# A change to a kernel

A Trainium2 kernel in raw Bass. Each change is traced through the code before it is run; then its result is given, and at the end why.

## The inputs

The reference program's inputs, by name, type and shape:

~~~text
L0_attn_x: float32 [32, 256, 128]
L0_attn_W_in: float32 [128, 256]
L0_attn_b_in: float32 [256]
L0_attn_basis_real: float32 [256, 8]
L0_attn_basis_imag: float32 [256, 8]
L0_attn_ln_w: float32 [16]
L0_attn_ln_b: float32 [16]
L0_attn_theta: float32 [8]
L0_attn_omega: float32 [8]
L0_attn_sigma: float32 [8]
L0_attn_W_sp: float32 [8, 256]
L0_attn_b_sp: float32 [256]
L0_attn_W_g: float32 [256, 256]
L0_attn_b_g: float32 [256]
L0_attn_W_out: float32 [256, 128]
L0_attn_b_out: float32 [128]
L0_attn_norm_w: float32 [128]
L0_attn_norm_b: float32 [128]
L0_ffn_Wq: float32 [128, 128]
L0_ffn_Wk: float32 [128, 128]
L0_ffn_Wv: float32 [128, 128]
L0_ffn_Wo: float32 [128, 128]
L0_ffn_g1: float32 [128]
L0_ffn_b1: float32 [128]
L0_ffn_g2: float32 [128]
L0_ffn_b2: float32 [128]
L0_ffn_Wg: float32 [128, 8]
L0_ffn_W1: float32 [8, 128, 64]
L0_ffn_W2: float32 [8, 64, 128]
~~~

## The kernel

This version passes the check below. Parts that the changes do not touch are left out, as marked.

~~~python
from contextlib import ExitStack
import concourse.bass as bass
from concourse import mybir
F32 = mybir.dt.float32
BF16 = mybir.dt.bfloat16
U32 = mybir.dt.uint32
ALU = mybir.AluOpType
ACT = mybir.ActivationFunctionType
AX_X = mybir.AxisListType.X
EPS = 1e-5
P = 128
HEADS = 16
GROUP = 4
GROUPS = HEADS // GROUP
TERMS = ((0, 0), (0, 1), (1, 0), (0, 2), (2, 0), (1, 1))
PART_ROW = 32
SHIFT_ROW = PART_ROW + 8 * len(TERMS)
STACK_ROWS = SHIFT_ROW + 2
UNROLL = 4
P_RING = 8
GATE_COLS = 96
class Batch:
    def __init__(self, turn, offset):
        self.turn, self.offset = turn, offset
    def ago(self, n):
        return Batch(self.turn, self.offset - n)
    def past(self, n):
        return self.turn is not None or self.offset >= n
    def turnof(self, n):
        return self.offset % n
    def index(self):
        return self.offset if self.turn is None else self.turn * UNROLL + self.offset
class Count:
    def __init__(self, sem, per, every=1):
        self.sem, self.per, self.every = sem, per, every
    def at(self, b, n=None):
        value = self.per * (b.offset // self.every) + (self.per if n is None else n)
        assert value > 0
        if b.turn is None:
            return value
        return b.turn * (self.per * (UNROLL // self.every)) + value
def build(nc, x, W_in, b_in, W_sp_bias, W_g, b_g, W_out, b_out, norm_w, norm_b,
          Wq, Wk, Wv, Wo, g1, b1, g2, b2, Wgate, W1, W2, out):
    B, T, D = x.shape
    TT = T // P
    DIN = W_in.shape[1]
    FB = DIN // P
    DK = D // HEADS
    E, _, EH = W1.shape
    HB = E * EH // P
    EPB = P // EH
    N = T
    assert D == P and TT == 2 and DIN == 2 * P and DK == 8 and EPB == 2 and E == 8
    SCALE = float(DK) ** -0.5
    with ExitStack() as ctx:
        def sb(name, shape, dt=F32):
            return ctx.enter_context(nc.sbuf_tensor(name, shape, dt))
        def bank(name):
            return ctx.enter_context(nc.psum_tensor(name, [P, 512], F32))
        def sem(name):
            return ctx.enter_context(nc.semaphore(name))
        def count(name, per, every=1):
            if every == 1:
                return Count(sem(name), per)
            return [Count(sem(f"{name}{k}"), per, every) for k in range(every)]
        ident = sb("ident", [P, P])
        minus_half = sb("minus_half", [P, 2 * TT])
        iota_e = sb("iota_e", [P, E])
        w_in = sb("w_in", [P, DIN])
        w_inT = sb("w_inT", [P, FB, P])
        w_g = sb("w_g", [P, FB, DIN])
        b_in_c = sb("b_in_c", [P, FB])
        b_g_c = sb("b_g_c", [P, FB])
        b_sp_c = sb("b_sp_c", [P, FB])
        w_z = sb("w_z", [P, DIN])
        b_z = sb("b_z", [P, FB])
        b_z_half = sb("b_z_half", [P, FB])
        w_out = sb("w_out", [P, FB, D])
        w_outs = sb("w_outs", [P, FB, D])
        b_out_r = sb("b_out_r", [P, D])
        norm_w_r = sb("norm_w_r", [P, D])
        norm_b_r = sb("norm_b_r", [P, D])
        w_qkv = sb("w_qkv", [P, 3, D])
        w_qkvs = sb("w_qkvs", [P, 3, D])
        w_o = sb("w_o", [P, D])
        g1_c = sb("g1_c", [P, 1])
        b1_c = sb("b1_c", [P, 1])
        g2_c = sb("g2_c", [P, 1])
        b2_c = sb("b2_c", [P, 1])
        b_qk = sb("b_qk", [P, 2])
        b_v = sb("b_v", [P, 1])
        ones = sb("ones", [P, P])
        b_v_wide = sb("b_v_wide", [P, P])
        b2_wide = sb("b2_wide", [P, P])
        c_row = sb("c_row", [P, D])
        w_gate = sb("w_gate", [P, E])
        w_gates = sb("w_gates", [P, GATE_COLS])
        b_gate_r = sb("b_gate_r", [P, E])
        w_1 = sb("w_1", [P, E, EH])
        w_1s = sb("w_1s", [P, E * EH])
        b_1 = sb("b_1", [P, HB])
        w_2 = sb("w_2", [P, HB, D])
        xin = sb("xin", [P, 2, TT, D])
# ... lines 104 to 107 left out
        L = sb("L", [P, 2, TT, D])
        Lb = sb("Lb", [P, TT, D])
        xb = sb("xb", [P, 2, TT, D])
        LT = sb("LT", [P, N])
# ... lines 112 to 121 left out
        x1 = sb("x1", [P, 2, TT, D])
        x1_kept = sb("x1_kept", [P, 4, TT, D])
        stats3 = sb("stats3", [P, TT, 6])
        mv3 = sb("mv3", [P, 2, TT, 2])
        ve3 = sb("ve3", [P, 2, TT])
        rstd3 = sb("rstd3", [P, 2, 2, TT])
        n3 = sb("n3", [P, TT, D])
        L3 = sb("L3", [P, TT, D])
# ... lines 130 to 162 left out
        mix_w = sb("mix_w", [P, TT, E])
# ... lines 164 to 167 left out
        ob = sb("ob", [P, TT, D])
        mix_dram = nc.dram_tensor("mix_dram", [E, N], F32, kind="Internal").ap()
        bank_s = [bank(f"bank_s{k}") for k in range(2)]
        bank_m = [bank(f"bank_m{k}") for k in range(2)]
        bank_o = bank("bank_o")
        bank_a = bank("bank_a")
        bank_c = bank("bank_c")
        bank_d = bank("bank_d")
        carrier = sem("carrier")
        s_load = sem("s_load")
        s_const = sem("s_const")
        s_zero = sem("s_zero")
        s_set = sem("s_set")
        s_fold_v = sem("s_fold_v")
        s_fold_p = sem("s_fold_p")
        x_in = count("x_in", 16, 2)
# ... lines 184 to 187 left out
        L_ok = count("L_ok", TT)
        Lb_ok = count("Lb_ok", 1)
        xb_ok = count("xb_ok", 1)
# ... lines 191 to 207 left out
        rstd3_ok = count("rstd3_ok", 1)
        n3_ok = count("n3_ok", TT)
        L3_ok = count("L3_ok", TT)
        kept = count("kept", 1)
        L3c_ok = count("L3c_ok", 1)
# ... lines 213 to 259 left out
        mw_ok = count("mw_ok", 1)
        mwT_up = count("mwT_up", 1)
        mwT_ok = count("mwT_ok", 1)
# ... lines 263 to 265 left out
        h_ok = count("h_ok", HB)
        hw_ok = count("hw_ok", 1)
        y_up = count("y_up", 1)
        ob_ok = count("ob_ok", 1)
        o_out = count("o_out", 16)
        FIRST, LOOP0 = -4, 4
        TURNS = (B - 4 - LOOP0) // UNROLL
        AFTER = LOOP0 + UNROLL * TURNS
        LAST = B + 3
        def slots(eng, slot):
            def batches(s, turn=None):
                def at(ahead):
                    b = s + ahead
                    return Batch(turn, b) if turn is not None or 0 <= b < B else None
                return at
            for s in range(FIRST, LOOP0):
                slot(batches(s))
            with eng.Fori(0, TURNS) as turn:
                for u in range(UNROLL):
                    slot(batches(LOOP0 + u, turn))
            for s in range(AFTER, LAST):
                slot(batches(s))
        def carry(eng, b):
            if b.turn is not None:
                eng.sem_inc(carrier, 1)
        block = ctx.enter_context(nc.Block())
        @block.sync
        def _(eng):
            def row(v):
                return v.rearrange("(o n) -> o n", o=1).broadcast_to([P, v.shape[0]])
            def cols(v):
                return v.rearrange("(c p) -> p c", p=P)
            loads = [
                (w_in[:, :], W_in), (w_g[:, :, :], W_g.rearrange("(j p) n -> p j n", p=P)),
                (b_in_c[:, :], cols(b_in)), (b_g_c[:, :], cols(b_g)), (b_sp_c[:, :], cols(W_sp_bias)),
                (w_out[:, :, :], W_out.rearrange("(j p) n -> p j n", p=P)),
                (b_out_r[:, :], row(b_out)), (norm_w_r[:, :], row(norm_w)), (norm_b_r[:, :], row(norm_b)),
                (w_qkv[:, 0, :], Wq), (w_qkv[:, 1, :], Wk), (w_qkv[:, 2, :], Wv), (w_o[:, :], Wo),
                (g1_c[:, :], cols(g1)), (b1_c[:, :], cols(b1)), (g2_c[:, :], cols(g2)), (b2_c[:, :], cols(b2)),
                (w_gate[:, :], Wgate), (w_1[:, :, :], W1.rearrange("e d h -> d e h")),
                (w_2[:, :, :], W2.rearrange("(j o) h d -> (o h) j d", o=EPB)),
            ]
            for to, of in loads:
                eng.dma_start(to, of, allow_slow_non_contiguous=True).then_inc(s_load, 16)
            assert len(loads) == LOADS
            def slot(at):
# ... lines 312 to 315 left out
                if b:
                    k = b.turnof(2)
                    if b.past(2):
                        eng.wait_ge(xb_ok.sem, xb_ok.at(b.ago(2)))
                        carry(eng, b)
                        eng.wait_ge(L_ok.sem, L_ok.at(b.ago(2)))
                        carry(eng, b)
                    eng.dma_start(xin[:, k, :, :], x[b.index(), :, :].rearrange("(t p) d -> p t d", p=P))\
                       .then_inc(x_in[k].sem, 16)
# ... lines 325 to 330 left out
                if b:
# ... lines 332 to 343 left out
                    for o in range(EPB):
                        eng.dma_start(mix_wide[o * EH:(o + 1) * EH, :, :],
                                      src[o:o + 1, :, :].broadcast_to([EH, HB, N])).then_inc(mw_wide.sem, 16)
                b = at(0)
                if b:
# ... lines 349 to 365 left out
                b = at(-3)
                if b:
                    eng.wait_ge(ob_ok.sem, ob_ok.at(b))
                    carry(eng, b)
                    eng.dma_start(out[b.index(), :, :].rearrange("(t p) d -> p t d", p=P), ob[:, :, :])\
                       .then_inc(o_out.sem, 16)
            def stack_up(b, part):
                for t, pair in enumerate(TERMS):
                    for which, stack in enumerate((q_stack[b.turnof(4)], k_stack[b.turnof(4)])):
                        if pair[which] == part:
                            row = PART_ROW + DK * t
                            eng.dma_start(stack[row:row + DK, :, :], parts[:, part, which, :])\
                               .then_inc(stacked[b.turnof(2)].sem, 16)
            def shift(b, half):
                k4, k2 = b.turnof(4), b.turnof(2)
                eng.wait_ge(mlo_ok.sem, mlo_ok.at(b, half + 1))
                carry(eng, b)
                eng.wait_ge(mhi_ok.sem, mhi_ok.at(b, half + 1))
                carry(eng, b)
                if b.past(4):
                    eng.wait_ge(s_up.sem, s_up.at(b.ago(4)))
                    carry(eng, b)
                hs = slice(half * (HEADS // 2), (half + 1) * (HEADS // 2))
                eng.dma_start(q_stack[k4][SHIFT_ROW:SHIFT_ROW + 1, hs, :], max_hi[:, half, :])\
                   .then_inc(shift_in[half][k2].sem, 16)
                eng.dma_start(q_stack[k4][SHIFT_ROW + 1:SHIFT_ROW + 2, hs, :], max_lo[:, half, :])\
                   .then_inc(shift_in[half][k2].sem, 16)
            slots(eng, slot)
            eng.wait_ge(o_out.sem, o_out.at(Batch(None, B - 1)))
        @block.gpsimd
        def _(eng):
            eng.memset(ident[:, :], 0.0).then_inc(s_zero, 1)
            eng.wait_ge(s_zero, 1)
            eng.affine_select(out=ident[:, :], in_=ident[:, :], compare_op=ALU.not_equal, fill=1.0, base=0,
# ... lines 400 to 415 left out
            eng.wait_ge(s_load, 16 * LOADS)
            def wide(v):
                return v[:, :].rearrange("p (o d) -> p o d", o=1).broadcast_to([P, TT, D])
            def slot(at):
# ... lines 420 to 482 left out
                if b:
# ... lines 484 to 488 left out
                    eng.tensor_tensor(rstd3[:, k, :, :].rearrange("p k t -> p (k t)"),
                                      ve3[:, :, :].rearrange("p k t -> p (k t)"), minus_half[:, 0:2 * TT],
                                      ALU.pow).then_inc(rstd3_ok.sem, 1)
                b = at(2)
                if b:
                    k4 = b.turnof(4)
# ... lines 495 to 499 left out
                    eng.wait_ge(L3_ok.sem, L3_ok.at(b))
                    if b.past(4):
                        eng.wait_ge(x2_ok.sem, x2_ok.at(b.ago(4)))
                    eng.tensor_tensor(L3c[:, k4, :, :], L3[:, :, :], wide(c_row), ALU.add).then_inc(L3c_ok.sem, 1)
                b = at(-1)
                if b:
# ... lines 506 to 518 left out
        def _(eng):
            eng.wait_ge(s_fold_v, FOLD_V)
            def slot(at):
                for h in range(HEADS):
# ... lines 523 to 562 left out
                    if b and h == 12:
                        eng.wait_ge(nT_up.sem, nT_up.at(b))
                        if b.past(1):
                            eng.wait_ge(qk_up.sem, qk_up.at(b.ago(1)))
                            eng.wait_ge(v_up.sem, v_up.at(b.ago(1)))
                        eng.activation(nT[:, :], bank_a[:, 0:N], ACT.Copy).then_inc(nT_ok.sem, 1)
                    if b and h == 14:
                        eng.wait_ge(qk_up.sem, qk_up.at(b))
                        if b.past(1):
# ... lines 572 to 582 left out
                    if b and h in (5, 7):
# ... lines 584 to 587 left out
                        for j in (j0, j0 + 1):
                            eng.activation(hid[:, j, :], bank_d[:, (j - j0) * N:(j - j0 + 1) * N], ACT.Relu,
                                           bias=b_1[:, j:j + 1]).then_inc(h_ok.sem, 1)
                    if b and h == 13:
                        eng.wait_ge(mwT_up.sem, mwT_up.at(b))
                        if b.past(1):
                            eng.wait_ge(mw_out.sem, mw_out.at(b.ago(1)))
                        eng.activation(mix_wT[:, :], bank_d[0:E, 0:N], ACT.Copy).then_inc(mwT_ok.sem, 1)
                    b = at(0)
                    if b:
# ... lines 598 to 619 left out
                    if b and h == 7:
# ... lines 621 to 624 left out
            def max_high(b, half):
                eng.wait_ge(mT_up.sem, mT_up.at(b, half + 1))
                if b.past(1):
                    eng.wait_ge(shift_in[half][b.turnof(2) ^ 1].sem, shift_in[half][b.turnof(2) ^ 1].at(b.ago(1)))
                eng.activation(max_hi[:, half, :], bank_c[0:HEADS // 2, 0:N], ACT.Copy).then_inc(mhi_ok.sem, 1)
            def turn_copy(b, u):
                eng.wait_ge(pv_up.sem, pv_up.at(b, 2 * u + 2))
                if b.past(1):
                    eng.wait_ge(tok_up.sem, tok_up.at(b.ago(1)))
                eng.activation(oT[:, 2 * u:2 * u + 2, :], bank_o[:, :], ACT.Copy).then_inc(oT_ok.sem, 1)
            slots(eng, slot)
        @block.vector
        def _(eng):
            steps = [0]
            def folded(ins):
                steps[0] += 1
                ins.then_inc(s_fold_v, 1)
# ... lines 642 to 646 left out
            eng.wait_ge(s_load, 16 * LOADS)
            eng.wait_ge(s_const, 4)
            for j in range(FB):
                folded(eng.tensor_scalar(w_outs[:, j, :], w_out[:, j, :], b_sp_c[:, j:j + 1], None, ALU.mult))
            for w in range(3):
                to = w_qkvs[:, w, :]
                of = w_qkv[:, w, :]
                if w < 2:
                    of = of.rearrange("p (h d) -> p d h", d=DK)
                    to = to.rearrange("p (d h) -> p d h", d=DK)
                folded(eng.tensor_scalar(to, of, g1_c[:, 0:1], SCALE if w == 0 else 1.0, ALU.mult, ALU.mult))
            folded(eng.tensor_scalar(w_1s[:, :], w_1[:, :, :].rearrange("p e h -> p (e h)"), g2_c[:, 0:1], None,
                                     ALU.mult))
            folded(eng.memset(w_gates[:, E:GATE_COLS], 0.0))
            folded(eng.tensor_scalar(w_gates[:, 0:E], w_gate[:, :], g2_c[:, 0:1], None, ALU.mult))
            folded(eng.tensor_scalar(b2_wide[:, :], ones[:, :], b2_c[:, 0:1], None, ALU.mult))
            for w in range(2):
                folded(eng.tensor_scalar(x1[:, 0, w, :].rearrange("p (d h) -> p d h", d=DK),
                                         w_qkv[:, w, :].rearrange("p (h d) -> p d h", d=DK), 1.0, None, ALU.mult))
            assert steps[0] == FOLD_READY
            eng.wait_ge(s_fold_p, 1)
            folded(eng.tensor_copy(w_inT[:, :, :].rearrange("p j n -> p (j n)"), bank_a[:, 0:DIN]))
            eng.wait_ge(s_fold_p, 2)
            folded(eng.tensor_copy(b_v[:, :], bank_d[:, 0:1]))
            eng.wait_ge(s_fold_v, steps[0])
            folded(eng.tensor_scalar(b_v_wide[:, :], ones[:, :], b_v[:, 0:1], None, ALU.mult))
            assert steps[0] == FOLD_V_WIDE
            folded(eng.tensor_tensor(b_z[:, :], bank_c[:, 0:FB], b_g_c[:, :], ALU.add))
            folded(eng.tensor_scalar(b_qk[:, 0:1], bank_c[:, FB:FB + 1], SCALE, None, ALU.mult))
            folded(eng.tensor_copy(b_qk[:, 1:2], bank_c[:, FB + 1:FB + 2]))
            folded(eng.tensor_copy(b_1[:, :], bank_c[:, FB + 2:FB + 2 + HB]))
            eng.wait_ge(s_fold_v, steps[0])
            folded(eng.tensor_scalar(b_z_half[:, :], b_z[:, :], 0.5, None, ALU.mult))
            eng.wait_ge(s_fold_p, 3)
            folded(eng.tensor_copy(w_z[:, :], bank_a[:, 0:DIN]))
            folded(eng.tensor_copy(c_row[:, :], bank_s[0][:, 0:D]))
            folded(eng.tensor_copy(b_gate_r[:, :], bank_s[0][:, D:D + E]))
            assert steps[0] == FOLD_V
            eng.wait_ge(s_fold_v, FOLD_V)
            def stats(src, st, st_ok, mv, ok, b):
                for t in range(TT):
                    eng.bn_stats(st[:, t, :], src[:, t, :]).then_inc(st_ok.sem, 1)
                for t in range(TT):
                    eng.wait_ge(st_ok.sem, st_ok.at(b, t + 1))
                    carry(eng, b)
                    eng.bn_aggr(mv[:, t, :], st[:, t, :]).then_inc(ok.sem, 1)
            def centred(to, src, mv, rs, ok, b):
                for t in range(TT):
                    eng.tensor_scalar(to[:, t, :], src[:, t, :], mv[:, t, 0:1], rs[:, t:t + 1],
                                      ALU.subtract, ALU.mult).then_inc(ok.sem, 1)
            def epsilon(ve, mv, ok, mv_ok, read, b):
                if b.past(1):
                    eng.wait_ge(read.sem, read.at(b.ago(1)))
                eng.wait_ge(mv_ok.sem, mv_ok.at(b))
                eng.tensor_scalar(ve[:, :], mv[:, :, 1], EPS, None, ALU.add).then_inc(ok.sem, 1)
            def slot(at):
                for h in range(HEADS):
# ... lines 704 to 752 left out
                    if b and h == 9:
                        eng.wait_ge(y_up.sem, y_up.at(b))
                        eng.wait_ge(x12_ok.sem, x12_ok.at(b))
                        if b.past(1):
                            eng.wait_ge(o_out.sem, o_out.at(b.ago(1)))
                        eng.tensor_tensor(ob[:, :, :].rearrange("p t d -> p (t d)"), bank_d[:, 0:TT * D],
                                          x12[:, b.turnof(4), :, :].rearrange("p t d -> p (t d)"), ALU.add)\
# ... lines 760 to 770 left out
                    if b:
# ... lines 772 to 775 left out
                        eng.tensor_reduce(neg_max[:, b.turnof(2), :, h],
                                          bank_m[h % 2][:, :].rearrange("p (t n) -> p t n", t=TT), AX_X, ALU.max,
                                          negate=True).then_inc(m_ok.sem, 1)
                    b = at(4)
                    if b:
                        k = b.turnof(2)
                        if h == 0:
                            eng.wait_ge(x_in[k].sem, x_in[k].at(b))
                            if b.past(1):
                                eng.wait_ge(ve1_ok.sem, ve1_ok.at(b.ago(1)))
# ... lines 786 to 795 left out
                    if b:
# ... lines 797 to 822 left out
                        if h == 9:
                            eng.wait_ge(rstd3_ok.sem, rstd3_ok.at(b))
                            if b.past(1):
                                eng.wait_ge(nT_up.sem, nT_up.at(b.ago(1)))
                            centred(n3, x1[:, k], mv3[:, k], rstd3[:, k, 1], n3_ok, b)
                    b = at(2)
                    if b and h == 5:
                        k = b.turnof(2)
                        eng.wait_ge(rstd3_ok.sem, rstd3_ok.at(b))
                        if b.past(1):
                            eng.wait_ge(L3c_ok.sem, L3c_ok.at(b.ago(1)))
                        centred(L3, x1[:, k], mv3[:, k], rstd3[:, k, 0], L3_ok, b)
# ... lines 835 to 849 left out
                    if b:
# ... lines 851 to 864 left out
                        if h == 7:
# ... lines 866 to 869 left out
                        if h == 8:
                            eng.wait_ge(eg_ok.sem, eg_ok.at(b))
                            eng.tensor_scalar(denom[:, :], e_gap[:, :], 1.0, None, ALU.add).then_inc(den_ok.sem, 1)
                            eng.wait_ge(den_ok.sem, den_ok.at(b))
                            eng.reciprocal(prob2[:, 0, :], denom[:, :]).then_inc(p1_ok.sem, 1)
                        if h == 9:
# ... lines 876 to 878 left out
                        if h == 10:
                            eng.wait_ge(atf_ok.sem, atf_ok.at(b))
                            eng.wait_ge(p2_ok.sem, p2_ok.at(b))
                            if b.past(1):
                                eng.wait_ge(mw_ok.sem, mw_ok.at(b.ago(1)))
                            for t in range(TT):
                                for n in range(2):
# ... lines 886 to 888 left out
                        if h == 11:
                            eng.wait_ge(pick_ok.sem, pick_ok.at(b))
                            if b.past(1):
                                eng.wait_ge(mwT_up.sem, mwT_up.at(b.ago(1)))
                            eng.tensor_tensor(mix_w[:, :, :], pick[:, 0, :, :], pick[:, 1, :, :], ALU.add)\
                               .then_inc(mw_ok.sem, 1)
            def max_low(b, half):
                eng.wait_ge(mhi_ok.sem, mhi_ok.at(b, half + 1))
                if b.past(1):
                    eng.wait_ge(shift_in[half][b.turnof(2) ^ 1].sem, shift_in[half][b.turnof(2) ^ 1].at(b.ago(1)))
                eng.tensor_tensor(max_lo[:, half, :], bank_c[0:HEADS // 2, 0:N], max_hi[:, half, :],
                                  ALU.subtract).then_inc(mlo_ok.sem, 1)
            slots(eng, slot)
        @block.tensor
        def _(eng):
            eng.wait_ge(s_load, 16 * LOADS)
            eng.wait_ge(s_const, 4)
            for j in range(FB):
                ins = eng.transpose(bank_a[:, j * P:(j + 1) * P], w_in[:, j * P:(j + 1) * P], ident[:, :])
            ins.then_inc(s_fold_p, 1)
            eng.wait_ge(s_fold_v, FOLD_READY)
            ins = eng.matmul(bank_d[:, 0:1], w_qkv[:, 2, :], b1_c[:, 0:1], start=True, stop=True)
# ... lines 911 to 914 left out
            for w in range(2):
                ins = eng.matmul(bank_c[:, FB + w:FB + w + 1], x1[:, 0, w, :], b1_c[:, 0:1], start=True, stop=True)
            for j in range(HB):
                ins = eng.matmul(bank_c[:, FB + 2 + j:FB + 3 + j],
                                 w_1[:, :, :].rearrange("p e h -> p (e h)")[:, j * P:(j + 1) * P],
                                 b2_c[:, 0:1], start=True, stop=True)
            ins.then_inc(s_fold_p, 1)
            eng.wait_ge(s_fold_v, FOLD_V_WIDE)
            for j in range(FB):
                ins = eng.matmul(bank_a[:, 0:DIN], w_inT[:, j, :], w_g[:, j, :], start=(j == 0), stop=(j == FB - 1))
            ins = eng.matmul(bank_s[0][:, 0:D], b_v_wide[:, :], w_o[:, :], start=True, stop=True)
            ins = eng.matmul(bank_s[0][:, D:D + E], b2_wide[:, :], w_gate[:, :], start=True, stop=True)
            ins.then_inc(s_fold_p, 1)
            eng.wait_ge(s_fold_v, FOLD_V)
            def slot(at):
                for h in range(HEADS):
# ... lines 931 to 1001 left out
                    if b:
                        k = b.turnof(2)
                        if h == 3:
                            eng.wait_ge(L_ok.sem, L_ok.at(b))
                            LT_free(b, at)
                            for t in range(TT):
# ... lines 1008 to 1047 left out
                    if b:
                        k = b.turnof(2)
                        if h == 0:
                            eng.wait_ge(n4_ok.sem, n4_ok.at(b))
                            if b.past(1):
                                eng.wait_ge(mwT_ok.sem, mwT_ok.at(b.ago(1)))
                            for t in range(TT):
                                ins = eng.transpose(bank_d[:, t * P:(t + 1) * P], n4[:, t, :], ident[:, :])
# ... lines 1056 to 1075 left out
                    b = at(-3)
                    if b and h == 8:
                        eng.wait_ge(hw_ok.sem, hw_ok.at(b))
                        if at(-2):
                            eng.wait_ge(h_ok.sem, h_ok.at(b.ago(-1)))
                        else:
                            eng.wait_ge(mwT_ok.sem, mwT_ok.at(b))
# ... lines 1083 to 1087 left out
                    b = at(-2)
                    if b:
                        if h == 12:
                            eng.wait_ge(mw_ok.sem, mw_ok.at(b))
                            if b.past(1):
                                eng.wait_ge(ob_ok.sem, ob_ok.at(b.ago(1)))
                            else:
                                eng.wait_ge(h_ok.sem, h_ok.at(b))
                            for t in range(TT):
                                ins = eng.transpose(bank_d[0:E, t * P:(t + 1) * P], mix_w[:, t, :], ident[:, :])
                            ins.then_inc(mwT_up.sem, 1)
            def LT_free(b, at):
                if b.past(2):
                    eng.wait_ge(v_ok.sem, v_ok.at(b.ago(2)))
                elif b.past(1):
                    eng.wait_ge(r_ok.sem, r_ok.at(b.ago(1)))
# ... lines 1104 to 1134 left out
LOADS = 20
FOLD_READY = 11
FOLD_V_WIDE = 14
FOLD_V = 22
VECTOR_SETS = (0, 1)
POOL_SETS = (2, 3)
SET_VECTOR = len(VECTOR_SETS)
SET_POOL = 3 + len(POOL_SETS)
_INS = ["L0_attn_x", "L0_attn_W_in", "L0_attn_b_in", "L0_attn_b_sp", "L0_attn_W_g", "L0_attn_b_g", "L0_attn_W_out",
        "L0_attn_b_out", "L0_attn_norm_w", "L0_attn_norm_b", "L0_ffn_Wq", "L0_ffn_Wk", "L0_ffn_Wv", "L0_ffn_Wo",
        "L0_ffn_g1", "L0_ffn_b1", "L0_ffn_g2", "L0_ffn_b2", "L0_ffn_Wg", "L0_ffn_W1", "L0_ffn_W2"]
def kernel(**inputs):
# ... lines 1147 to 1152 left out
    for name in _INS:
        v = _np.ascontiguousarray(inputs[name])
        arrays[f"in_{name}_dram"] = v
        args.append(nc.dram_tensor(f"in_{name}_dram", v.shape, _mybir.dt.from_np(v.dtype), kind="ExternalInput").ap())
    shape = inputs["L0_attn_x"].shape
    args.append(nc.dram_tensor("out_0_dram", shape, _mybir.dt.float32, kind="ExternalOutput").ap())
# ... lines 1159 to 1162 left out
~~~

## The check

Each version is built for the chip and then run in the instruction-level simulator with its race detector on. The run must end, and the outputs must be finite and agree with the reference within bounds. A version can fail by a data race, a semaphore race, a deadlock, NaN or inf, wrong values, a read of memory that it has not written, or a refusal by the build. The simulator fills memory that was never written with NaN and refuses most reads of bytes that still belong to an earlier tile.

## Change 1, to the kernel above

~~~diff
--- before.py
+++ after.py
@@ -174,6 +174,7 @@
         bank_c = bank("bank_c")
         bank_d = bank("bank_d")
         carrier = sem("carrier")
+        s_load_mix = sem("s_load_mix")
         s_load = sem("s_load")
         s_const = sem("s_const")
         s_zero = sem("s_zero")
@@ -295,33 +296,13 @@
                 return v.rearrange("(o n) -> o n", o=1).broadcast_to([P, v.shape[0]])
             def cols(v):
                 return v.rearrange("(c p) -> p c", p=P)
-            loads = [
-                (w_in[:, :], W_in), (w_g[:, :, :], W_g.rearrange("(j p) n -> p j n", p=P)),
-                (b_in_c[:, :], cols(b_in)), (b_g_c[:, :], cols(b_g)), (b_sp_c[:, :], cols(W_sp_bias)),
-                (w_out[:, :, :], W_out.rearrange("(j p) n -> p j n", p=P)),
-                (b_out_r[:, :], row(b_out)), (norm_w_r[:, :], row(norm_w)), (norm_b_r[:, :], row(norm_b)),
-                (w_qkv[:, 0, :], Wq), (w_qkv[:, 1, :], Wk), (w_qkv[:, 2, :], Wv), (w_o[:, :], Wo),
-                (g1_c[:, :], cols(g1)), (b1_c[:, :], cols(b1)), (g2_c[:, :], cols(g2)), (b2_c[:, :], cols(b2)),
-                (w_gate[:, :], Wgate), (w_1[:, :, :], W1.rearrange("e d h -> d e h")),
-                (w_2[:, :, :], W2.rearrange("(j o) h d -> (o h) j d", o=EPB)),
-            ]
-            for to, of in loads:
-                eng.dma_start(to, of, allow_slow_non_contiguous=True).then_inc(s_load, 16)
-            assert len(loads) == LOADS
             def slot(at):
                 b = at(0)
                 if b:
                     shift(b, 0)
                 b = at(4)
-                if b:
-                    k = b.turnof(2)
-                    if b.past(2):
-                        eng.wait_ge(xb_ok.sem, xb_ok.at(b.ago(2)))
-                        carry(eng, b)
-                        eng.wait_ge(L_ok.sem, L_ok.at(b.ago(2)))
-                        carry(eng, b)
-                    eng.dma_start(xin[:, k, :, :], x[b.index(), :, :].rearrange("(t p) d -> p t d", p=P))\
-                       .then_inc(x_in[k].sem, 16)
+                if b and b.past(1):
+                    load_x(b)
                 b = at(1)
                 if b:
                     eng.wait_ge(low_ok.sem, low_ok.at(b))
@@ -344,6 +325,9 @@
                     for o in range(EPB):
                         eng.dma_start(mix_wide[o * EH:(o + 1) * EH, :, :],
                                       src[o:o + 1, :, :].broadcast_to([EH, HB, N])).then_inc(mw_wide.sem, 16)
+                b = at(-4)
+                if b:
+                    store(b)
                 b = at(0)
                 if b:
                     shift(b, 1)
@@ -363,12 +347,20 @@
                     eng.wait_ge(mid_ok.sem, mid_ok.at(b))
                     carry(eng, b)
                     stack_up(b, 1)
-                b = at(-3)
-                if b:
-                    eng.wait_ge(ob_ok.sem, ob_ok.at(b))
+            def store(b):
+                eng.wait_ge(ob_ok.sem, ob_ok.at(b))
+                carry(eng, b)
+                eng.dma_start(out[b.index(), :, :].rearrange("(t p) d -> p t d", p=P), ob[:, :, :])\
+                   .then_inc(o_out.sem, 16)
+            def load_x(b):
+                k = b.turnof(2)
+                if b.past(2):
+                    eng.wait_ge(xb_ok.sem, xb_ok.at(b.ago(2)))
                     carry(eng, b)
-                    eng.dma_start(out[b.index(), :, :].rearrange("(t p) d -> p t d", p=P), ob[:, :, :])\
-                       .then_inc(o_out.sem, 16)
+                    eng.wait_ge(L_ok.sem, L_ok.at(b.ago(2)))
+                    carry(eng, b)
+                eng.dma_start(xin[:, k, :, :], x[b.index(), :, :].rearrange("(t p) d -> p t d", p=P))\
+                   .then_inc(x_in[k].sem, 16)
             def stack_up(b, part):
                 for t, pair in enumerate(TERMS):
                     for which, stack in enumerate((q_stack[b.turnof(4)], k_stack[b.turnof(4)])):
@@ -390,7 +382,26 @@
                    .then_inc(shift_in[half][k2].sem, 16)
                 eng.dma_start(q_stack[k4][SHIFT_ROW + 1:SHIFT_ROW + 2, hs, :], max_lo[:, half, :])\
                    .then_inc(shift_in[half][k2].sem, 16)
+            mix_loads = [
+                (w_in[:, :], W_in), (w_g[:, :, :], W_g.rearrange("(j p) n -> p j n", p=P)),
+                (b_in_c[:, :], cols(b_in)), (b_g_c[:, :], cols(b_g)), (b_sp_c[:, :], cols(W_sp_bias)),
+                (w_out[:, :, :], W_out.rearrange("(j p) n -> p j n", p=P)),
+                (b_out_r[:, :], row(b_out)), (norm_w_r[:, :], row(norm_w)), (norm_b_r[:, :], row(norm_b)),
+            ]
+            loads = [
+                (w_qkv[:, 0, :], Wq), (w_qkv[:, 1, :], Wk), (w_qkv[:, 2, :], Wv), (w_o[:, :], Wo),
+                (g1_c[:, :], cols(g1)), (b1_c[:, :], cols(b1)), (g2_c[:, :], cols(g2)), (b2_c[:, :], cols(b2)),
+                (w_gate[:, :], Wgate), (w_1[:, :, :], W1.rearrange("e d h -> d e h")),
+                (w_2[:, :, :], W2.rearrange("(j o) h d -> (o h) j d", o=EPB)),
+            ]
+            assert (len(mix_loads), len(loads)) == (MIX_LOADS, LOADS)
+            for to, of in mix_loads:
+                eng.dma_start(to, of, allow_slow_non_contiguous=True).then_inc(s_load_mix, 16)
+            load_x(Batch(None, 0))
+            for to, of in loads:
+                eng.dma_start(to, of, allow_slow_non_contiguous=True).then_inc(s_load, 16)
             slots(eng, slot)
+            store(Batch(None, B - 1))
             eng.wait_ge(o_out.sem, o_out.at(Batch(None, B - 1)))
         @block.gpsimd
         def _(eng):
@@ -413,7 +424,7 @@
                 eng.memset(k_stack[k][64:STACK_ROWS, :, :], 1.0).then_inc(s_zero, 1)
                 eng.wait_ge(s_zero, 3 + done)
             assert 3 + len(POOL_SETS) == SET_POOL
-            eng.wait_ge(s_load, 16 * LOADS)
+            eng.wait_ge(s_load_mix, 16 * MIX_LOADS)
             def wide(v):
                 return v[:, :].rearrange("p (o d) -> p o d", o=1).broadcast_to([P, TT, D])
             def slot(at):
@@ -491,12 +502,21 @@
                                       ALU.pow).then_inc(rstd3_ok.sem, 1)
                 b = at(2)
                 if b:
-                    k4 = b.turnof(4)
+                    k, k4 = b.turnof(2), b.turnof(4)
                     eng.wait_ge(mid_ok.sem, mid_ok.at(b))
                     if b.past(1):
                         eng.wait_ge(stacked[b.ago(1).turnof(2)].sem, stacked[b.ago(1).turnof(2)].at(b.ago(1)))
                     eng.tensor_tensor(parts[:, 2, :, :], rest[:, :, :], parts[:, 1, :, :], ALU.subtract)\
                        .then_inc(low_ok.sem, 1)
+                    eng.wait_ge(rstd3_ok.sem, rstd3_ok.at(b))
+                    if b.past(1):
+                        eng.wait_ge(L3c_ok.sem, L3c_ok.at(b.ago(1)))
+                    carry(eng, b)
+                    for t in range(TT):
+                        eng.tensor_scalar(L3[:, t, :], x1[:, k, t, :], mv3[:, k, t, 0:1],
+                                          rstd3[:, k, 0, t:t + 1], ALU.subtract, ALU.mult).then_inc(L3_ok.sem, 1)
+                    if b.turn is None and b.offset == 0:
+                        eng.wait_ge(s_fold_v, FOLD_V)
                     eng.wait_ge(L3_ok.sem, L3_ok.at(b))
                     if b.past(4):
                         eng.wait_ge(x2_ok.sem, x2_ok.at(b.ago(4)))
@@ -517,7 +537,7 @@
             slots(eng, slot)
         @block.scalar
         def _(eng):
-            eng.wait_ge(s_fold_v, FOLD_V)
+            eng.wait_ge(s_fold_v, FOLD_MIX)
             def slot(at):
                 for h in range(HEADS):
                     b = at(2)
@@ -568,6 +588,8 @@
                         eng.activation(nT[:, :], bank_a[:, 0:N], ACT.Copy).then_inc(nT_ok.sem, 1)
                     if b and h == 14:
                         eng.wait_ge(qk_up.sem, qk_up.at(b))
+                        if b.turn is None and b.offset == 0:
+                            eng.wait_ge(s_fold_v, FOLD_V)
                         if b.past(1):
                             eng.wait_ge(rest_ok.sem, rest_ok.at(b.ago(1)))
                             eng.wait_ge(hi_ok.sem, hi_ok.at(b.ago(1)))
@@ -588,7 +610,7 @@
                         for j in (j0, j0 + 1):
                             eng.activation(hid[:, j, :], bank_d[:, (j - j0) * N:(j - j0 + 1) * N], ACT.Relu,
                                            bias=b_1[:, j:j + 1]).then_inc(h_ok.sem, 1)
-                    if b and h == 13:
+                    if b and h == 11:
                         eng.wait_ge(mwT_up.sem, mwT_up.at(b))
                         if b.past(1):
                             eng.wait_ge(mw_out.sem, mw_out.at(b.ago(1)))
@@ -617,7 +639,7 @@
                             eng.wait_ge(stacked[b.ago(1).turnof(2)].sem, stacked[b.ago(1).turnof(2)].at(b.ago(1)))
                         eng.activation(parts[:, 0, :, :], qk[:, :, :], ACT.Copy).then_inc(hi_ok.sem, 1)
                     b = at(-2)
-                    if b and h == 7:
+                    if b and h == 5:
                         eng.wait_ge(gap_ok.sem, gap_ok.at(b))
                         if b.past(1):
                             eng.wait_ge(p2_ok.sem, p2_ok.at(b.ago(1)))
@@ -644,45 +666,54 @@
                 eng.memset(k_stack[k][0:PART_ROW, :, :].bitcast(U32), 0)
                 eng.memset(k_stack[k][64:STACK_ROWS, :, :], 1.0).then_inc(s_set, 1)
             assert len(VECTOR_SETS) == SET_VECTOR
-            eng.wait_ge(s_load, 16 * LOADS)
-            eng.wait_ge(s_const, 4)
+            eng.wait_ge(s_load_mix, 16 * MIX_LOADS)
             for j in range(FB):
                 folded(eng.tensor_scalar(w_outs[:, j, :], w_out[:, j, :], b_sp_c[:, j:j + 1], None, ALU.mult))
-            for w in range(3):
-                to = w_qkvs[:, w, :]
-                of = w_qkv[:, w, :]
-                if w < 2:
-                    of = of.rearrange("p (h d) -> p d h", d=DK)
-                    to = to.rearrange("p (d h) -> p d h", d=DK)
-                folded(eng.tensor_scalar(to, of, g1_c[:, 0:1], SCALE if w == 0 else 1.0, ALU.mult, ALU.mult))
-            folded(eng.tensor_scalar(w_1s[:, :], w_1[:, :, :].rearrange("p e h -> p (e h)"), g2_c[:, 0:1], None,
-                                     ALU.mult))
-            folded(eng.memset(w_gates[:, E:GATE_COLS], 0.0))
-            folded(eng.tensor_scalar(w_gates[:, 0:E], w_gate[:, :], g2_c[:, 0:1], None, ALU.mult))
-            folded(eng.tensor_scalar(b2_wide[:, :], ones[:, :], b2_c[:, 0:1], None, ALU.mult))
-            for w in range(2):
-                folded(eng.tensor_scalar(x1[:, 0, w, :].rearrange("p (d h) -> p d h", d=DK),
-                                         w_qkv[:, w, :].rearrange("p (h d) -> p d h", d=DK), 1.0, None, ALU.mult))
-            assert steps[0] == FOLD_READY
             eng.wait_ge(s_fold_p, 1)
             folded(eng.tensor_copy(w_inT[:, :, :].rearrange("p j n -> p (j n)"), bank_a[:, 0:DIN]))
-            eng.wait_ge(s_fold_p, 2)
-            folded(eng.tensor_copy(b_v[:, :], bank_d[:, 0:1]))
-            eng.wait_ge(s_fold_v, steps[0])
-            folded(eng.tensor_scalar(b_v_wide[:, :], ones[:, :], b_v[:, 0:1], None, ALU.mult))
-            assert steps[0] == FOLD_V_WIDE
+            assert steps[0] == FOLD_TURNED
             folded(eng.tensor_tensor(b_z[:, :], bank_c[:, 0:FB], b_g_c[:, :], ALU.add))
-            folded(eng.tensor_scalar(b_qk[:, 0:1], bank_c[:, FB:FB + 1], SCALE, None, ALU.mult))
-            folded(eng.tensor_copy(b_qk[:, 1:2], bank_c[:, FB + 1:FB + 2]))
-            folded(eng.tensor_copy(b_1[:, :], bank_c[:, FB + 2:FB + 2 + HB]))
             eng.wait_ge(s_fold_v, steps[0])
             folded(eng.tensor_scalar(b_z_half[:, :], b_z[:, :], 0.5, None, ALU.mult))
-            eng.wait_ge(s_fold_p, 3)
-            folded(eng.tensor_copy(w_z[:, :], bank_a[:, 0:DIN]))
-            folded(eng.tensor_copy(c_row[:, :], bank_s[0][:, 0:D]))
-            folded(eng.tensor_copy(b_gate_r[:, :], bank_s[0][:, D:D + E]))
-            assert steps[0] == FOLD_V
-            eng.wait_ge(s_fold_v, FOLD_V)
+            eng.wait_ge(s_fold_p, 2)
+            folded(eng.tensor_copy(w_z[:, :], bank_d[:, 0:DIN]))
+            assert steps[0] == FOLD_MIX
+            eng.wait_ge(s_fold_v, FOLD_MIX)
+            def fold_gains():
+                eng.wait_ge(s_load, 16 * LOADS)
+                eng.wait_ge(s_const, 4)
+                for w in range(3):
+                    to = w_qkvs[:, w, :]
+                    of = w_qkv[:, w, :]
+                    if w < 2:
+                        of = of.rearrange("p (h d) -> p d h", d=DK)
+                        to = to.rearrange("p (d h) -> p d h", d=DK)
+                    folded(eng.tensor_scalar(to, of, g1_c[:, 0:1], SCALE if w == 0 else 1.0, ALU.mult, ALU.mult))
+                folded(eng.tensor_scalar(w_1s[:, :], w_1[:, :, :].rearrange("p e h -> p (e h)"), g2_c[:, 0:1], None,
+                                         ALU.mult))
+                folded(eng.memset(w_gates[:, E:GATE_COLS], 0.0))
+                folded(eng.tensor_scalar(w_gates[:, 0:E], w_gate[:, :], g2_c[:, 0:1], None, ALU.mult))
+                folded(eng.tensor_scalar(b2_wide[:, :], ones[:, :], b2_c[:, 0:1], None, ALU.mult))
+                for w in range(2):
+                    folded(eng.tensor_scalar(x1[:, 0, w, :].rearrange("p (d h) -> p d h", d=DK),
+                                             w_qkv[:, w, :].rearrange("p (h d) -> p d h", d=DK), 1.0, None,
+                                             ALU.mult))
+                assert steps[0] == FOLD_READY
+            def fold_columns():
+                eng.wait_ge(s_fold_p, 3)
+                folded(eng.tensor_copy(b_v[:, :], bank_d[:, 0:1]))
+                eng.wait_ge(s_fold_v, steps[0])
+                folded(eng.tensor_scalar(b_v_wide[:, :], ones[:, :], b_v[:, 0:1], None, ALU.mult))
+                assert steps[0] == FOLD_V_WIDE
+                folded(eng.tensor_scalar(b_qk[:, 0:1], bank_c[:, 0:1], SCALE, None, ALU.mult))
+                folded(eng.tensor_copy(b_qk[:, 1:2], bank_c[:, 1:2]))
+                folded(eng.tensor_copy(b_1[:, :], bank_c[:, 2:2 + HB]))
+            def fold_rows():
+                eng.wait_ge(s_fold_p, 4)
+                folded(eng.tensor_copy(c_row[:, :], bank_s[0][:, 0:D]))
+                folded(eng.tensor_copy(b_gate_r[:, :], bank_s[0][:, D:D + E]))
+                assert steps[0] == FOLD_V
+                eng.wait_ge(s_fold_v, FOLD_V)
             def stats(src, st, st_ok, mv, ok, b):
                 for t in range(TT):
                     eng.bn_stats(st[:, t, :], src[:, t, :]).then_inc(st_ok.sem, 1)
@@ -750,7 +781,7 @@
                                               Lb[:, :, :].rearrange("p t d -> p (t d)"), ALU.add)\
                                .then_inc(r_ok.sem, 1)
                     b = at(-3)
-                    if b and h == 9:
+                    if b and h == 13:
                         eng.wait_ge(y_up.sem, y_up.at(b))
                         eng.wait_ge(x12_ok.sem, x12_ok.at(b))
                         if b.past(1):
@@ -777,6 +808,13 @@
                                           bank_m[h % 2][:, :].rearrange("p (t n) -> p t n", t=TT), AX_X, ALU.max,
                                           negate=True).then_inc(m_ok.sem, 1)
                     b = at(4)
+                    if b and b.turn is None and b.offset == 0:
+                        if h == 3:
+                            fold_gains()
+                        if h == 8:
+                            fold_columns()
+                        if h == 11:
+                            fold_rows()
                     if b:
                         k = b.turnof(2)
                         if h == 0:
@@ -825,13 +863,6 @@
                             if b.past(1):
                                 eng.wait_ge(nT_up.sem, nT_up.at(b.ago(1)))
                             centred(n3, x1[:, k], mv3[:, k], rstd3[:, k, 1], n3_ok, b)
-                    b = at(2)
-                    if b and h == 5:
-                        k = b.turnof(2)
-                        eng.wait_ge(rstd3_ok.sem, rstd3_ok.at(b))
-                        if b.past(1):
-                            eng.wait_ge(L3c_ok.sem, L3c_ok.at(b.ago(1)))
-                        centred(L3, x1[:, k], mv3[:, k], rstd3[:, k, 0], L3_ok, b)
                     b = at(-1)
                     if b:
                         if h == 12:
@@ -862,21 +893,21 @@
                                 eng.wait_ge(eg_ok.sem, eg_ok.at(b.ago(1)))
                             eng.tensor_tensor(gap[:, :], top[:, :, 1], top[:, :, 0], ALU.subtract)\
                                .then_inc(gap_ok.sem, 1)
-                        if h == 7:
+                        if h == 6:
                             eng.wait_ge(at_ok.sem, at_ok.at(b))
                             if b.past(1):
                                 eng.wait_ge(pick_ok.sem, pick_ok.at(b.ago(1)))
                             eng.tensor_copy(top_atf[:, :, :], top_at[:, :, :]).then_inc(atf_ok.sem, 1)
-                        if h == 8:
+                        if h == 6:
                             eng.wait_ge(eg_ok.sem, eg_ok.at(b))
                             eng.tensor_scalar(denom[:, :], e_gap[:, :], 1.0, None, ALU.add).then_inc(den_ok.sem, 1)
                             eng.wait_ge(den_ok.sem, den_ok.at(b))
                             eng.reciprocal(prob2[:, 0, :], denom[:, :]).then_inc(p1_ok.sem, 1)
-                        if h == 9:
+                        if h == 7:
                             eng.wait_ge(p1_ok.sem, p1_ok.at(b))
                             eng.tensor_tensor(prob2[:, 1, :], prob2[:, 0, :], e_gap[:, :], ALU.mult)\
                                .then_inc(p2_ok.sem, 1)
-                        if h == 10:
+                        if h == 8:
                             eng.wait_ge(atf_ok.sem, atf_ok.at(b))
                             eng.wait_ge(p2_ok.sem, p2_ok.at(b))
                             if b.past(1):
@@ -886,7 +917,7 @@
                                     eng.tensor_scalar(pick[:, n, t, :], iota_e[:, :], top_atf[:, t, n:n + 1],
                                                       prob2[:, n, t:t + 1], ALU.is_equal, ALU.mult)\
                                        .then_inc(pick_ok.sem, 1)
-                        if h == 11:
+                        if h == 9:
                             eng.wait_ge(pick_ok.sem, pick_ok.at(b))
                             if b.past(1):
                                 eng.wait_ge(mwT_up.sem, mwT_up.at(b.ago(1)))
@@ -901,31 +932,35 @@
             slots(eng, slot)
         @block.tensor
         def _(eng):
-            eng.wait_ge(s_load, 16 * LOADS)
+            eng.wait_ge(s_load_mix, 16 * MIX_LOADS)
             eng.wait_ge(s_const, 4)
             for j in range(FB):
                 ins = eng.transpose(bank_a[:, j * P:(j + 1) * P], w_in[:, j * P:(j + 1) * P], ident[:, :])
-            ins.then_inc(s_fold_p, 1)
-            eng.wait_ge(s_fold_v, FOLD_READY)
-            ins = eng.matmul(bank_d[:, 0:1], w_qkv[:, 2, :], b1_c[:, 0:1], start=True, stop=True)
             for f in range(FB):
                 for j in range(FB):
                     ins = eng.matmul(bank_c[:, f:f + 1], w_g[:, j, f * P:(f + 1) * P], b_in_c[:, j:j + 1],
                                      start=(j == 0), stop=(j == FB - 1))
-            for w in range(2):
-                ins = eng.matmul(bank_c[:, FB + w:FB + w + 1], x1[:, 0, w, :], b1_c[:, 0:1], start=True, stop=True)
-            for j in range(HB):
-                ins = eng.matmul(bank_c[:, FB + 2 + j:FB + 3 + j],
-                                 w_1[:, :, :].rearrange("p e h -> p (e h)")[:, j * P:(j + 1) * P],
-                                 b2_c[:, 0:1], start=True, stop=True)
             ins.then_inc(s_fold_p, 1)
-            eng.wait_ge(s_fold_v, FOLD_V_WIDE)
+            eng.wait_ge(s_fold_v, FOLD_TURNED)
             for j in range(FB):
-                ins = eng.matmul(bank_a[:, 0:DIN], w_inT[:, j, :], w_g[:, j, :], start=(j == 0), stop=(j == FB - 1))
-            ins = eng.matmul(bank_s[0][:, 0:D], b_v_wide[:, :], w_o[:, :], start=True, stop=True)
-            ins = eng.matmul(bank_s[0][:, D:D + E], b2_wide[:, :], w_gate[:, :], start=True, stop=True)
+                ins = eng.matmul(bank_d[:, 0:DIN], w_inT[:, j, :], w_g[:, j, :], start=(j == 0), stop=(j == FB - 1))
             ins.then_inc(s_fold_p, 1)
-            eng.wait_ge(s_fold_v, FOLD_V)
+            eng.wait_ge(s_fold_v, FOLD_MIX)
+            def fold_columns():
+                eng.wait_ge(s_fold_v, FOLD_READY)
+                ins = eng.matmul(bank_d[:, 0:1], w_qkv[:, 2, :], b1_c[:, 0:1], start=True, stop=True)
+                for w in range(2):
+                    ins = eng.matmul(bank_c[:, w:w + 1], x1[:, 0, w, :], b1_c[:, 0:1], start=True, stop=True)
+                for j in range(HB):
+                    ins = eng.matmul(bank_c[:, 2 + j:3 + j],
+                                     w_1[:, :, :].rearrange("p e h -> p (e h)")[:, j * P:(j + 1) * P],
+                                     b2_c[:, 0:1], start=True, stop=True)
+                ins.then_inc(s_fold_p, 1)
+            def fold_rows():
+                eng.wait_ge(s_fold_v, FOLD_V_WIDE)
+                ins = eng.matmul(bank_s[0][:, 0:D], b_v_wide[:, :], w_o[:, :], start=True, stop=True)
+                ins = eng.matmul(bank_s[0][:, D:D + E], b2_wide[:, :], w_gate[:, :], start=True, stop=True)
+                ins.then_inc(s_fold_p, 1)
             def slot(at):
                 for h in range(HEADS):
                     b = at(0)
@@ -999,6 +1034,11 @@
                                              start=True, stop=True)
                         ins.then_inc(att_up.sem, 1)
                     b = at(4)
+                    if b and b.turn is None and b.offset == 0:
+                        if h == 7:
+                            fold_columns()
+                        if h == 10:
+                            fold_rows()
                     if b:
                         k = b.turnof(2)
                         if h == 3:
@@ -1049,7 +1089,9 @@
                         k = b.turnof(2)
                         if h == 0:
                             eng.wait_ge(n4_ok.sem, n4_ok.at(b))
-                            if b.past(1):
+                            if b.past(2):
+                                eng.wait_ge(ob_ok.sem, ob_ok.at(b.ago(2)))
+                            elif b.past(1):
                                 eng.wait_ge(mwT_ok.sem, mwT_ok.at(b.ago(1)))
                             for t in range(TT):
                                 ins = eng.transpose(bank_d[:, t * P:(t + 1) * P], n4[:, t, :], ident[:, :])
@@ -1073,11 +1115,19 @@
                                                  w_1s[:, j * P:(j + 1) * P], n4T[:, b.turnof(2), :],
                                                  start=True, stop=True)
                             ins.then_inc(h_up.sem, 1)
+                    b = at(-2)
+                    if b:
+                        if h == 10:
+                            eng.wait_ge(mw_ok.sem, mw_ok.at(b))
+                            eng.wait_ge(h_ok.sem, h_ok.at(b))
+                            for t in range(TT):
+                                ins = eng.transpose(bank_d[0:E, t * P:(t + 1) * P], mix_w[:, t, :], ident[:, :])
+                            ins.then_inc(mwT_up.sem, 1)
                     b = at(-3)
-                    if b and h == 8:
+                    if b and h == 12:
                         eng.wait_ge(hw_ok.sem, hw_ok.at(b))
                         if at(-2):
-                            eng.wait_ge(h_ok.sem, h_ok.at(b.ago(-1)))
+                            eng.wait_ge(mwT_ok.sem, mwT_ok.at(b.ago(-1)))
                         else:
                             eng.wait_ge(mwT_ok.sem, mwT_ok.at(b))
                         for t in range(TT):
@@ -1085,17 +1135,6 @@
                                 ins = eng.matmul(bank_d[:, t * D:(t + 1) * D], hidw[:, j, t * P:(t + 1) * P],
                                                  w_2[:, j, :], start=(j == 0), stop=(j == HB - 1))
                         ins.then_inc(y_up.sem, 1)
-                    b = at(-2)
-                    if b:
-                        if h == 12:
-                            eng.wait_ge(mw_ok.sem, mw_ok.at(b))
-                            if b.past(1):
-                                eng.wait_ge(ob_ok.sem, ob_ok.at(b.ago(1)))
-                            else:
-                                eng.wait_ge(h_ok.sem, h_ok.at(b))
-                            for t in range(TT):
-                                ins = eng.transpose(bank_d[0:E, t * P:(t + 1) * P], mix_w[:, t, :], ident[:, :])
-                            ins.then_inc(mwT_up.sem, 1)
             def LT_free(b, at):
                 if b.past(2):
                     eng.wait_ge(v_ok.sem, v_ok.at(b.ago(2)))
@@ -1132,12 +1171,15 @@
                                          start=(t == 0), stop=(t == TT - 1))
                 ins.then_inc(pv_up.sem, 1)
             slots(eng, slot)
-LOADS = 20
-FOLD_READY = 11
-FOLD_V_WIDE = 14
+MIX_LOADS = 9
+LOADS = 11
+FOLD_TURNED = 3
+FOLD_MIX = 6
+FOLD_READY = 15
+FOLD_V_WIDE = 17
 FOLD_V = 22
-VECTOR_SETS = (0, 1)
-POOL_SETS = (2, 3)
+VECTOR_SETS = (0,)
+POOL_SETS = (1, 2, 3)
 SET_VECTOR = len(VECTOR_SETS)
 SET_POOL = 3 + len(POOL_SETS)
 _INS = ["L0_attn_x", "L0_attn_W_in", "L0_attn_b_in", "L0_attn_b_sp", "L0_attn_W_g", "L0_attn_b_g", "L0_attn_W_out",
~~~

### Trace

1. The diff in order:
   - Sync: new semaphore `s_load_mix`. The loads split into 9 on it and 11 on `s_load`. `load_x(Batch(None, 0))` sits between them. The store moves from `at(-3)` to `at(-4)`, plus a last `store` after the slots.
   - GpSimd: waits only for the mix loads. It now writes `L3` from `x1`, `mv3` and `rstd3`, and waits FOLD_V at batch 0.
   - Scalar: starts at FOLD_MIX and waits FOLD_V at h 14. The `mix_wT` copy moves from h 13 to 11, the gap step from 7 to 5.
   - Vector: the fold splits into a prologue and three functions at batch 0, h 3, 8 and 11. `ob` moves from 9 to 13, the `L3` block is gone, and the routing steps move to h 6-9.
   - Tensor: `w_z` goes to `bank_d`, with fold functions at h 7 and 10. The waits on `bank_d` are reordered: `mix_w` transpose at h 10, y at h 12.
   - Constants, and one initial stack moves from VectorE to GpSimd.

2. Do the load counts hold? The mix list has 2 + 3 + 1 + 3 = 9 entries. The rest has 4 + 4 + 1 + 1 + 1 = 11. Each wait asks for the full total, 144 or 176, so no partial DMA increment can meet it. The Trainium skill's DMA page makes the full count the landing signal.

3. Do the fold counts hold? `w_outs` gives 2 and `w_inT` 3, which is FOLD_TURNED. `b_z`, `b_z_half` and `w_z` give 6, FOLD_MIX. `fold_gains` adds 3 + 1 + 1 + 1 + 1 + 2 = 9, giving 15. `b_v` and `b_v_wide` give 17; `b_qk` twice and `b_1` give 20; `c_row` and `b_gate_r` give 22. The `s_fold_p` increments are 1 (turned weights and `bank_c`), 2 (`w_z`), 3 (columns), 4 (rows). VectorE waits for exactly these values, and every assert agrees.

4. Can the interleaved fold deadlock? In slot -4, VectorE h 3 reaches 15 and TensorE h 7 waits for 15. VectorE h 8 waits for `s_fold_p` 3, and TensorE h 10 waits for 17, produced at VectorE h 8. VectorE h 11 waits for 4. The printed chain runs forward in h.

5. Are the fold's banks reused too early? Tensor writes `bank_d` column 0 only after FOLD_MIX, by which point `w_z` has been read. `bank_c` columns 0 and 1 were read by `b_z`, also below 6. After `fold_rows` TensorE holds only 17, while reads 18 to 22 may still run. Scalar's batch 0 q/k copies wait `eng.wait_ge(s_fold_v, FOLD_V)`. The n3 transposes for batch 0 need VectorE h 9 of a later slot, after its own FOLD_V wait. The visible later users therefore stand behind 22. Left-out mix matmuls of slot -4 cannot be checked for their bank.

6. Who sees folded data? `c_row` is read by GpSimd after its batch 0 wait for FOLD_V. `b_1` is read by Scalar well after h 14. `w_qkvs`, `w_1s` and `w_gates` are within step 15, and Tensor waits for 17. `ones` is read after `s_const` 4 inside `fold_gains`. The scratch in `x1[:, 0, ...]` is consumed by `s_fold_p` 3, which VectorE waits for at h 8 of slot -4.

7. Does the x load keep its semaphore exact? Batch 0 loads in the preamble on `x_in[0]`. The slot loads only `if b and b.past(1)`, so batch 0 is not loaded twice. Inside the loop `past(1)` is always true and offsets start at 8.

8. Does the store cover each batch once? Slots end at B+2, so `at(-4)` ends at B-2 and the final `store` takes B-1. The first is slot 4, offset 0, turn 0, where `ob_ok.at` gives 1. VectorE writes `ob` of s-3 at h 13 after `o_out.at(b.ago(1))`, the store of s-4, which sync issues in the same slot s. That store needs only the `ob` of slot s-1. Sync issues `shift(b, 0)` and the mix transfers first; the mix batch is left out. If it is s-2, `mwT` at Scalar h 11 needs Tensor h 10 and VectorE h 9, all before h 13. The printed waits form no cycle.

9. `bank_d` in slot s, with c = s-2. The transpose at h 0 waits `ob_ok.at(b.ago(2))`, the read of y(c-2) made at h 13 of slot s-1. For c = 1 it waits `mwT_ok` of 0. At h 10 the `mix_w` transpose waits `h_ok.at(b)`, both hidden halves. At h 12 y(c-1) waits `mwT_ok.at(b.ago(-1))`, which is c. In slot B+2 the else branch waits for B-1. Each writer therefore follows the last reader, and no bank collision appears.

10. The routing moves: Scalar's h 5 gap step precedes VectorE's `eg_ok` wait at h 6. `p1` is at h 6, `p2` 7, `pick` 8, `mw_ok` 9, then Tensor 10 and Scalar 11. `mix_w` still waits `mwT_up` of b-1. The line that places the gap itself is left out, but it stands before these in the VectorE block.

11. `L3` on GpSimd: are its operands legal and written? All are SBUF fp32, with `[P, 1]` scalars. `rstd3_ok.at(b)` is waited on, and `rstd3` of b follows `ve3`, which follows `mv3` and `x1` of b. The reuse of `L3` waits `L3c_ok` of b-1.

12. Is the other direction ordered? VectorE formerly read `x1[:, k]` itself, and its wait on `L3c_ok` left with that block. Batch b+2 reuses slot k of `x1` and `mv3` in slot b-1, going by the n3 block's place before `at(2)`. The n3 wait on `rstd3_ok` comes too late, being after those writes. The writer's waits are left out. GpSimd is one issue queue, so any VectorE wait on a later GpSimd result would cover the read if the detector follows that order. The Trainium skill's GPSIMD page warns that consecutive Pool instructions do not synchronise cores, though a given core works its share in order, and these reads and later results are lane-matched. Candidates are the first norm's rstd at `at(4)` and the `at(-1)` work placed after `at(2)`. Neither is visible enough to settle it, and in the first slots `at(-1)` is empty.

13. The initial stacks: VECTOR_SETS (0,) gives SET_VECTOR 1, and POOL_SETS gives SET_POOL 6, matching `3 + len(POOL_SETS)`. Both are tied by asserts. The sync waits using them are left out.

14. Weighing: counts, banks and stores close on printed lines. The riskiest access is GpSimd's `L3` read of `x1` and `mv3` against their rewrite two batches later. No printed line is shown to break it, and the GpSimd results VectorE must await each slot likely close it. The forecast is a pass, with a data race on `x1` or `mv3` as the main alternative.

Verdict before the run: it passes the check (chance of passing: 64 in 100).

### Result

The version failed with a data race.

~~~text
PsumBankConflict: PSUM bank conflict (core 0): PE WRITE(bank_d) and the earlier DVE READ(bank_d) both use PSUM bank 7, partitions 0-31, and nothing orders them: the earlier instruction is DVE instruction #2328 and engine PE is only synchronized with DVE instructions through #2327.
Prior Instruction I-5169 : DVE TensorTensor wait:S[o_out]>=480 out=[dt.float32@ob_set:[[256, 128], [1, 256]]] in=[dt.float32@bank_d_set:[[512, 128], [1, 256]], dt.float32@x12_set+512:[[1024, 128], [1, 256]]] op=AluOpType.add  update:S[ob_ok]++1
Current Instruction I-8052 :  PE Matmult wait:S[mwT_ok]>=32 out=[dt.float32@bank_d_set:[[512, 128], [1, 128]]] in=[dt.float32@w_2_set:[[512, 128], [1, 128]], dt.float32@hidw_set:[[1024, 128], [1, 128]]] start_tensor_calc=True stop_tensor_calc=False tile_size=(128, 128) tile_position=(0, 0) 
~~~

## Trying a fix

The message pairs a TensorE write of `bank_d` waiting `mwT_ok` >= 32 with VectorE's `ob` add waiting `o_out` >= 480. The add waits `o_out.at(b.ago(1))`, and 480 is 16 * 30, so it is batch 30, at h 13 of slot 33. The write is y(31), at h 12 of slot 34, in the `else` branch: the sum 32 is batch 31, the last. Change 1 moved `ob` behind `mwT_ok(31)`, made at h 11 of slot 33, and left the release of `bank_d` to the h 0 transpose of the next batch. Slot 34 has no batch at -2, so that wait never runs. Step 9 passed this branch wrongly. The `else` branch must wait `ob_ok` of b-1. It replaces `mwT_ok(31)`, which y(30) already awaited. No other printed `bank_d` writer lacks its last reader.

~~~diff
--- before.py
+++ after.py
@@ -1130,5 +1130,5 @@
                             eng.wait_ge(mwT_ok.sem, mwT_ok.at(b.ago(-1)))
                         else:
-                            eng.wait_ge(mwT_ok.sem, mwT_ok.at(b))
+                            eng.wait_ge(ob_ok.sem, ob_ok.at(b.ago(1)))
                         for t in range(TT):
                             for j in range(HB):
~~~

TensorE now waits for `ob_ok` 31, whose increment is the very add in the message. That add stands one slot earlier and needs only y(30), `x12` and the store of batch 29, so no cycle arises. Increment 32 follows y(31), hence follows the wait. The reported conflict lies in the last slot, so earlier accesses were likely already checked. What remains is the final `ob`, the last store and the values, which could still hide a fault. Chance of passing: 92 in 100.

The patched version passed the check.

The run confirms that one wait on `ob_ok` for batch 30 closes the reported conflict and that the check finds no second fault behind it; the patched version was not run on a chip. The patch cures the fault. It gives up only the unsafe overlap of y(31) with that read, and change 1 otherwise stays whole. The same wait placed before both branches at h 12 would also serve if it stood under `if b.past(1):`, since for batch 0 `ob_ok.at(b.ago(1))` gives 0 and fails the assert in `Count.at`.

## Why change 1 failed

The rule that decides the case is that TensorE may not write a PSUM bank while nothing orders the write after VectorE's read of it. A wait on an earlier reader, here Scalar's copy, does not supply that order once a later reader follows it.

Before the change, the `mix_w` transpose at h 12 waited `ob_ok.at(b.ago(1))`, and the `ob` add stood at h 9. The `mwT_ok` wait of the `else` branch therefore came after that read too.

On a chip the missing order is real: y(31) could overwrite y(30), and the Trainium skill's PSUM page says a PE write and a VectorE read together in one bank and quadrant raise `PSUM_COLLISION`. Not run.

The trace in hindsight. Step 9 failed: "In slot B+2 the else branch waits for B-1. Each writer therefore follows the last reader". It noted the wait but not which reader that wait covers. The step relied on the h 0 transposes for `ob_ok`, without seeing that `if b:` removes them in slot 34. The line that sets `b` for those transposes is left out; that it is `at(-2)` is inferred from their waits.

The removed block was the warning: its wait on `ob_ok` had no full replacement, since the new transpose at h 10 waits only `mw_ok` and `h_ok`. It could not simply keep the old wait, because the `ob` add of b-1 now needs y(b-1), which TensorE issues at h 12 of the same slot.

Step 14's "counts, banks and stores close on printed lines" was therefore false. Its main alternative, `x1` or `mv3` in step 12, is not the pair in the message; the patched version keeps those accesses and passed, which settles nothing about a chip.

To carry over. When a change reorders users of one PSUM bank and moves a reuse wait to the next batch's first write, trace the drain slots where no next batch exists, and check that each write there is still ordered after the last reader, not only after an earlier one.
